# A change to a kernel

A Trainium2 kernel in raw Bass. Each change is traced through the code before it is run; then its result is given, and at the end why.

## The inputs

The reference program's inputs, by name, type and shape:

~~~text
x: float32 [1250, 1024]
src: int32 [21250]
dst: int32 [21250]
edge_type_8: int32 [21250]
L0_gnn_weight: float32 [8, 1024, 1024]
L0_gnn_root: float32 [1024, 1024]
L0_gnn_bias: float32 [1024]
L0_gnn_w_gate: float32 [2048, 1024]
L0_gnn_b_gate: float32 [1024]
L0_ffn_gate_w: float32 [8, 1024]
L0_ffn_w1: float32 [8, 1024, 256]
L0_ffn_w2: float32 [8, 256, 1024]
L0_ffn_w3: float32 [8, 1024, 256]
~~~

## The kernel

This version passes the check below. Parts that the changes do not touch are left out, as marked.

~~~python
import numpy as np
import concourse.bass as bass
from concourse import mybir
from contextlib import ExitStack
F32 = mybir.dt.float32
F32R = mybir.dt.float32r
BF16 = mybir.dt.bfloat16
I32 = mybir.dt.int32
U32 = mybir.dt.uint32
ALU = mybir.AluOpType
ACT = mybir.ActivationFunctionType
AX = mybir.AxisListType
P = 128
BANK = 512
EPS = 1e-5
GROUP = 2
def shapes(x, src, weight, w1, gate_w):
    s = {}
    s["N"], s["D"] = x.shape
    s["E"] = src.shape[0]
    s["R"] = weight.shape[0]
    s["X"], _, s["H"] = w1.shape
    s["NT"] = -(-s["N"] // P)
    s["NP"] = s["NT"] * P
    s["KC"] = s["D"] // P
    s["HC"] = s["H"] // P
    s["EFULL"] = s["E"] // P
    s["EREST"] = s["E"] - s["EFULL"] * P
    s["ECOLS"] = 168
    pad = GROUP * P
    groups = (s["E"] + s["NT"] * (pad - 1)) // pad
    s["ET"] = -(-groups // 2) * 2 * GROUP
    s["MT"] = (2 * s["N"] + s["X"] * (P - 1)) // P
    s["MTE"] = s["MT"] + s["MT"] % 2
    return s
def build_program(nc, x, src, dst, edge_type, weight, root, bias, w_gate, b_gate,
                  gate_w, w1, w2, w3, out):
    s = shapes(x, src, weight, w1, gate_w)
    N, D, R, X, H, NT, NP, KC, HC = (s[k] for k in ("N", "D", "R", "X", "H", "NT", "NP", "KC", "HC"))
    E, EFULL, EREST, ECOLS, ET, MT, MTE = (
# ... lines 41 to 51 stand in the diff
        class Zone:
            def __init__(self, start, length):
                self.at, self.end, self.start = start, start + length, start
            def put(self, name, shape, dt):
                n = size[dt] * int(np.prod(shape[1:]))
                n = -(-n // 32) * 32
                assert self.at + n <= self.end, (name, self.at + n - self.end)
                t = nc.alloc_sbuf_tensor_at(name, shape, dt, offset=self.at)
                self.at += n
                return t
        KB = 1024
        base = -(-nc.sbuf_base // 32) * 32
        LIMIT = nc.sbuf_base + nc.sbuf_bytes_remaining
        keep = Zone(base, 13 * KB // 2)
        OFF_T = base + 13 * KB // 2
        OFF_STAGE = OFF_T + 80 * KB
        OFF_YOUT = OFF_STAGE + 8 * KB
        OFF_W0 = OFF_YOUT + 8 * KB
        OFF_W1 = OFF_W0 + 32 * KB
        OFF_END = OFF_W1 + 32 * KB
        ident = keep.put("ident", [P, P], F32)
        iota = keep.put("iota", [P, 257], F32)
        lanes = keep.put("lanes", [P, 1], F32)
        mean = keep.put("mean", [P, NT], F32)
        rstd = keep.put("rstd", [P, NT], F32)
        edge_row = keep.put("edge_row", [P, ET], I32)
        edge_dst = keep.put("edge_dst", [P, ET], F32)
        edge_key = keep.put("edge_key", [P, ET], I32)
        edge_w = keep.put("edge_w", [P, ET], F32)
        tile_block = keep.put("tile_block", [P, ET], I32)
        tri = keep.put("tri", [P, P], BF16)
        ones = keep.put("ones", [P, P], BF16)
        acc = nc.alloc_sbuf_tensor_at("acc", [P, NT * D], F32, offset=OFF_END)
        def dram(name, shape, dt=F32):
            return nc.dram_tensor(name, shape, dt, kind="Internal").ap()
        Y = dram("Y", (R * NP, D))
        YX = dram("YX", (2, NP, D))
        INV = dram("INV", (KEYS, 1))
# ... lines 90 to 104 left out
        place_lo = z2.put("place_lo", [P, ECOLS], F32)
        place_hi = z2.put("place_hi", [P, ECOLS], F32)
        val_src = z2.put("val_src", [P, ECOLS], F32)
        val_dst = z2.put("val_dst", [P, ECOLS], F32)
        key_hi = z2.put("key_hi", [P, ECOLS], F32)
        key_lo = z2.put("key_lo", [P, ECOLS], F32)
        blk_base = z2.put("blk_base", [P, NT], F32)
        z2t = Zone(z2.at, LIMIT - z2.at)
        onehot = z2t.put("onehot", [P, NT, ECOLS], BF16)
        before = z2t.put("before", [P, NT, ECOLS], F32)
        within = z2t.put("within", [P, 3 * ECOLS], F32)
        ones_f = z2t.put("ones_f", [P, ECOLS], F32)
        edge_tmp = z2t.put("edge_tmp", [P, ECOLS], I32)
        dlo = z2t.put("dlo", [P, ECOLS], F32)
        blk = z2t.put("blk", [P, ECOLS], F32)
        typ = z2t.put("typ", [P, ECOLS], F32)
        posf = z2t.put("posf", [P, ECOLS], F32)
        src_i = z2t.put("src_i", [P, ECOLS], I32)
        dst_i = z2t.put("dst_i", [P, ECOLS], I32)
        typ_i = z2t.put("typ_i", [P, ECOLS], I32)
# ... lines 125 to 129 left out
        stat = z2t.put("stat", [P, NT, 2, 6], F32)
        aggr = z2t.put("aggr", [P, NT, 2], F32)
        tmp10 = z2t.put("tmp10", [P, 4, NT], F32)
        def x_tile(j):
            return x_first[:, j] if j < XA else x_last[:, j - XA]
        LN_GROUPS = ((0, 1), (1, 2), (2, 3), (3, 4), (4, 6), (6, 8), (8, NT))
        xin = [sem(f"x_loaded{j}") for j in range(NT)]
        edges_set, edges_in = sem("edges_set"), sem("edges_in")
        consts = sem("consts_ready")
        onehot_ready, totals_done, totals_read, tri_done, tri_read = (
            sem("block_onehot_ready"), sem("column_totals_done"), sem("column_totals_read"),
            sem("ranks_done"), sem("ranks_read"))
        pad_set = sem("pad_rows_set")
        norm_ready, tr_done, hi_done, lo_done = (
            sem("norm_ready"), sem("transposed"), sem("xhi_written"), sem("xlo_written"))
        var_ready, sqrt_ready = sem("var_ready"), sem("sqrt_ready")
        groups = [list(range(a, min(a + 3, NT))) for a in range(0, NT, 3)]
        stage = nc.alloc_sbuf_tensor_at("w_stage", [P, 2, 2, HALF], F32, offset=OFF_STAGE)
        w_early = nc.alloc_sbuf_tensor_at("w_early", [P, 2, 2, HALF], F32, offset=OFF_YOUT)
        yout = nc.alloc_sbuf_tensor_at("y_out", [P, 4, HALF], F32, offset=OFF_YOUT)
        whi = [nc.alloc_sbuf_tensor_at(f"whi{h}", [P, KC, HALF], F32R, offset=o)
               for h, o in enumerate((OFF_W0, OFF_W1))]
        wlo = [nc.alloc_sbuf_tensor_at(f"wlo{h}", [P, KC, HALF], F32R, offset=o + 16 * KB)
# ... lines 153 to 158 stand in the diff
        oh_val = z2b.put("oh_val", [P, CPQ, 2, ET], F32R)
        oh_khi = z2b.put("oh_khi", [P, CPQ, KHI], BF16)
        oh_klo = z2b.put("oh_klo", [P, CPQ, 256], BF16)
        placed = z2b.put("placed", [P, 2, ET], F32)
        placed_i = z2b.put("placed_i", [P, 3, ET], I32)
        tfl = z2b.put("tfl", [P, 4, ET], F32)
        inv = z2b.put("inv", [KHI, 256], F32)
        YB, PLACE_BANK, COUNT_BANK = 4, psum[6], psum[7]
        w_in = [sem(f"w_stage_loaded{i}") for i in range(2)]
        early_in = [sem(f"w_early_loaded{i}") for i in range(2)]
        def staged(r, h, q):
            if isinstance(r, int) and (r, h) == (0, 0):
                return (stage[:, q], w_in[q], 16) if q < 2 else (w_early[:, q - 2], early_in[q - 2], 16)
            return stage[:, q % 2], w_in[q % 2], 16 * (r * 4 + h * 2 + q // 2)
        w_hi, w_lo = sem("w_hi_written"), sem("w_lo_written")
        y_ready, y_evac = sem("y_ready"), sem("y_evacuated")
        y_out = [sem(f"y_stored{i}") for i in range(YB)]
        cols_ready, cols_used = sem("onehots_ready"), sem("onehots_used")
        acc_set, inv_ready, inv_out, key_ready, w_gathered = (
            sem("acc_set"), sem("inv_ready"), sem("inv_stored"), sem("keys_ready"), sem("edge_w_gathered"))
        RANK_AFTER = ((0, NT - 1), (1, 3))
        FIRST_SPLITS, FIRST_LOADS = (3, 5, 7, 8), (4, 6, 8, 9)
        def w_rows(w, q, h):
            return w[2 * q * P:(2 * q + 2) * P, h * HALF:(h + 1) * HALF].rearrange("(k p) n -> p k n", p=P)
        with nc.Block() as block:
            @block.sync
            def _(sp):
                def load(r, h, q, first=False):
                    n = r * 8 + h * 4 + q
                    if not first:
                        sp.wait_ge(w_lo, n - 1)
                    w = (weight[bass.ds(r, 1)].rearrange("a k n -> (a k) n") if not isinstance(r, int)
                         else root if r == R else weight[r])
                    place, arrived, _ = staged(r, h, q)
                    sp.dma_start(place, w_rows(w, q, h)).then_inc(arrived, 16)
                def store(r, h, j):
                    m = r * 2 * NT + h * NT + j
                    sp.wait_ge(y_evac, m + 1)
                    sp.dma_start(Y[bass.ds(r * NP + j * P, P), h * HALF:(h + 1) * HALF],
                                 yout[:, (h * NT + j) % YB]).then_inc(y_out[(h * NT + j) % YB], 16)
                def load_x(*tiles):
                    for j in tiles:
                        if j == NT - 1:
                            sp.wait_ge(pad_set, 1)
                        sp.dma_start(x_tile(j)[:rows(j)], x[j * P:j * P + rows(j), :]).then_inc(xin[j], 16)
                load_x(0)
# ... lines 205 to 226 left out
                with sp.Fori(1, R - 1) as r:
                    relation(r)
                relation(R - 1, last=True)
                for i in range(YB):
                    sp.wait_ge(y_out[i], 16 * (R * 2 * NT // YB))
            @block.scalar
            def _(act):
# ... lines 234 to 281 left out
                with act.Fori(1, R - 1) as r:
                    relation(r)
                relation(R - 1)
            @block.vector
            def _(dve):
# ... lines 287 to 291 left out
                def columns(r, part, first=False):
                    if not first:
                        dve.wait_ge(cols_used, (r - 1) * 8 + part)
                    for i in range(CPQ):
                        c = (r - 1) * 8 * CPQ + part * CPQ + i
                        at = bass.ds(c, 1)
                        v.tensor_scalar(oh_lo[:, i], iota[:, 0:P], place_lo[:, at], None, ALU.is_equal)
                        v.tensor_scalar(oh_val[:, i, 0], iota[:, 0:ET], place_hi[:, at], val_src[:, at],
                                        ALU.is_equal, ALU.mult)
                        v.tensor_scalar(oh_val[:, i, 1], iota[:, 0:ET], place_hi[:, at], val_dst[:, at],
                                        ALU.is_equal, ALU.mult)
                        v.tensor_scalar(oh_khi[:, i], iota[:, 0:KHI], key_hi[:, at], None, ALU.is_equal)
                        ins = v.tensor_scalar(oh_klo[:, i], iota[:, 0:256], key_lo[:, at], None, ALU.is_equal)
                    ins.then_inc(cols_ready, 1)
                def edge_places():
# ... lines 307 to 313 left out
                    for j in range(NT):
                        ins = v.tensor_scalar(onehot[:, j, :], blk[:], float(j), None, ALU.is_equal)
# ... lines 316 to 318 left out
                    step(v.tensor_scalar(dlo[:], dlo[:], 1.0, float(R), ALU.add, ALU.mult))
                    step(v.tensor_tensor(val_dst[:], dlo[:], typ[:], ALU.add))
# ... lines 321 to 324 left out
                    step(v.scalar_tensor_tensor(key_lo[:], dlo[:], float(R), typ[:], ALU.mult, ALU.add))
                    for g, js in enumerate(groups):
                        dve.wait_ge(totals_done, g + 1)
                        for n, j in enumerate(js):
                            step(v.tensor_tensor_scan(before[:, j, :], ones_f[:], psum[4 + g][:, n * ECOLS:(n + 1) * ECOLS],
                                                      0.0, ALU.mult, ALU.add))
                            step(v.tensor_copy(cnt_f[:, 0, j:j + 1], before[:, j, ECOLS - 1:ECOLS]))
                            ins = v.tensor_tensor(before[:, j, :], before[:, j, :],
                                                  psum[4 + g][:, n * ECOLS:(n + 1) * ECOLS], ALU.subtract)
                            step(ins)
                    shift = (GROUP * P).bit_length() - 1
                    step(v.tensor_scalar(cnt_i[:, 0, :], cnt_f[:, 0, :], float(GROUP * P - 1), None, ALU.add))
# ... lines 337 to 339 left out
                    step(v.tensor_tensor_scan(cnt_f[:, 2, :], ones_f[:, 0:NT], cnt_f[:, 1, :], 0.0, ALU.mult, ALU.add))
# ... lines 341 to 343 left out
                    for g, js in enumerate(groups):
                        dve.wait_ge(tri_done, g + 1)
                        w = len(js) * ECOLS
                        step(v.tensor_tensor(within[:, :w], psum[4 + g][:, :w],
                                             before[:, js[0]:js[-1] + 1, :].rearrange("p j c -> p (j c)"), ALU.add))
                        for n, j in enumerate(js):
                            cut = within[:, n * ECOLS:(n + 1) * ECOLS]
                            step(v.scalar_tensor_tensor(cut, cut, blk_base[:, j:j + 1], onehot[:, j, :],
                                                        ALU.add, ALU.mult))
                            step(v.tensor_tensor(posf[:], posf[:], cut, ALU.add))
# ... lines 354 to 365 left out
                def normalize(g):
                    a, b = LN_GROUPS[g]
                    for j in range(a, b):
                        dve.wait_ge(xin[j], 16)
                        v.bn_stats(stat[:, j, 0, :], x_tile(j)[:, 0:HALF])
                        step1(v.bn_stats(stat[:, j, 1, :], x_tile(j)[:, HALF:D]))
                        step1(v.bn_aggr(aggr[:, j, :], stat[:, j, :, :].rearrange("p a b -> p (a b)")))
                    v.tensor_scalar(tmp10[:, 0, a:b], aggr[:, a:b, 1], EPS, None, ALU.add).then_inc(var_ready, 1)
# ... lines 374 to 379 left out
                    step1(v.tensor_scalar(tmp10[:, 3, a:b], tmp10[:, 3, a:b], -0.5, 1.5, ALU.mult, ALU.add))
# ... lines 381 to 422 left out
                step(v.tensor_copy(placed[:], PLACE_BANK[:, 0:2 * ET].rearrange("p (a t) -> p a t", a=2)))
                step(v.tensor_scalar(inv[:], COUNT_BANK[0:KHI, 0:256], 1.0, None, ALU.max))
                v.reciprocal(inv[:], inv[:]).then_inc(inv_ready, 1)
                step(v.tensor_copy(placed_i[:, 0], placed[:, 1]))
                step(v.tensor_scalar(placed_i[:, 1], placed_i[:, 0], 3, None, ALU.arith_shift_right))
                step(v.tensor_copy(edge_dst[:], placed_i[:, 1]))
                step(v.tensor_scalar(placed_i[:, 2], placed_i[:, 0], R - 1, None, ALU.bitwise_and))
                step(v.tensor_copy(tfl[:, 0], placed_i[:, 2]))
                step(v.scalar_tensor_tensor(edge_row[:], tfl[:, 0], float(NP), placed[:, 0], ALU.mult, ALU.add))
                step(v.tensor_scalar(tfl[:, 1], iota[:, 0:ET], float(P), None, ALU.mult))
                step(v.memset(tfl[:, 2], 0.0))
                for j in range(1, NT):
                    step(v.scalar_tensor_tensor(tfl[:, 2], tfl[:, 1], blk_base[:, j:j + 1], tfl[:, 2],
                                                ALU.is_ge, ALU.add))
                step(v.tensor_copy(tile_block[:], tfl[:, 2]))
                step(v.scalar_tensor_tensor(tfl[:, 3], tfl[:, 2], float(P * R), placed[:, 1], ALU.mult, ALU.add))
                v.tensor_scalar(edge_key[:], tfl[:, 3], -float(R), 0.0, ALU.add, ALU.max).then_inc(key_ready, 1)
                with dve.Fori(1 + SORT_R, R - 1) as r:
                    relation(r, False)
                relation(R - 1, False)
            @block.gpsimd
            def _(pool):
                built = sem("built")
                nc.gpsimd.memset(ident[:], 0.0).then_inc(built, 1)
                nc.gpsimd.memset(tri[:], 1.0).then_inc(built, 1)
                pool.wait_ge(built, 2)
                nc.gpsimd.affine_select(out=ident[:], in_=ident[:], compare_op=ALU.not_equal, fill=1.0,
                                        base=0, pattern=[[-1, P]], channel_multiplier=1).then_inc(consts, 1)
                nc.gpsimd.affine_select(out=tri[:], in_=tri[:], compare_op=ALU.is_gt, fill=0.0,
                                        base=0, pattern=[[1, P]], channel_multiplier=-1).then_inc(consts, 1)
                nc.gpsimd.memset(ones[:], 1.0).then_inc(consts, 1)
                nc.gpsimd.iota(iota[:], pattern=[[1, 257]], base=0, channel_multiplier=0,
                               allow_small_or_imprecise_dtypes=True).then_inc(consts, 1)
                nc.gpsimd.iota(lanes[:], pattern=[[1, 1]], base=0, channel_multiplier=1,
                               allow_small_or_imprecise_dtypes=True).then_inc(consts, 1)
                pool.wait_ge(edges_set, 1)
                for tile, vec in ((src_i, src), (dst_i, dst), (typ_i, edge_type)):
                    pool.dma_start(tile[:, 0:EFULL], vec[0:EFULL * P].rearrange("(p c) -> p c", p=P)
                                   ).then_inc(edges_in, 16)
                    pool.dma_start(tile[0:EREST, EFULL:EFULL + 1],
                                   vec[EFULL * P:E].rearrange("(p c) -> p c", c=1)).then_inc(edges_in, 16)
                pool.wait_ge(inv_ready, 1)
                pool.dma_start(INV.rearrange("(a b) c -> a (b c)", b=256), inv[:]).then_inc(inv_out, 16)
# ... lines 466 to 471 stand in the diff
                for j in range(NT):
                    pool.dma_start(acc[:, j * D:(j + 1) * D], bias.partition_broadcast(P)).then_inc(acc_set, 16)
                pool.wait_ge(w_gathered, 16 * ET)
                pool.wait_ge(acc_set, 16 * NT)
            @block.tensor
            def _(pe):
                def product(r, h, j, first=False):
                    m = r * 2 * NT + h * NT + j
                    slot = (h * NT + j) % YB
                    if first and h == 0:
                        pe.wait_ge(lo_done, 2 * (j + 1))
                    if not (first and h * NT + j < YB):
                        pe.wait_ge(y_evac, m + 1 - YB)
                    at = slice(j * P, (j + 1) * P)
                    for k in range(KC):
                        if j == 0 and k % 2 == 0:
                            pe.wait_ge(w_lo, r * 8 + h * 4 + k // 2 + 1)
                        pe.matmul(psum[slot][:], xhi[:, k, at], whi[h][:, k], start=(k == 0), stop=False)
                        pe.matmul(psum[slot][:], xhi[:, k, at], wlo[h][:, k], start=False, stop=False)
                        ins = pe.matmul(psum[slot][:], xlo[:, k, at], whi[h][:, k], start=False, stop=(k == KC - 1))
                    ins.then_inc(y_ready, 1)
                def columns(r, part, first=False, last=False):
                    pe.wait_ge(cols_ready, (r - 1) * 8 + part + 1)
                    for i in range(CPQ):
                        a, z = first and i == 0, last and i == CPQ - 1
                        pe.matmul(PLACE_BANK[:, 0:2 * ET], oh_lo[:, i],
                                  oh_val[:, i].rearrange("p a t -> p (a t)"), start=a, stop=z, skip_group_check=True)
                        ins = pe.matmul(COUNT_BANK[0:KHI, 0:256], oh_khi[:, i], oh_klo[:, i],
                                        start=a, stop=z, skip_group_check=True)
                    ins.then_inc(cols_used, 1)
                def ranks(left, done):
                    pe.wait_ge(onehot_ready, 1)
                    for g, js in enumerate(groups):
                        pe.matmul(psum[4 + g][:, :len(js) * ECOLS], left[:],
# ... lines 506 to 516 left out
                        ins.then_inc(tr_done, 1)
                pe.wait_ge(consts, 5)
                turn(0)
                turn(1)
                def relation(r, sorts, start=False, first=False, last=False):
                    for h in range(2):
                        for j in range(NT):
                            product(r, h, j, start)
                            if start and h == 0 and j + 2 < NT:
                                turn(j + 2)
                            if start and (h, j) == RANK_AFTER[0]:
                                ranks(ones, totals_done)
                            if start and (h, j) == RANK_AFTER[1]:
                                pe.wait_ge(totals_read, 1)
                                ranks(tri, tri_done)
                            if sorts and j % 2 == 1 and j < 8:
                                part = 4 * h + j // 2
                                columns(r, part, first and part == 0, last and part == 7)
                relation(0, False, start=True)
                relation(1, True, first=True)
                with pe.Fori(2, SORT_R) as r:
                    relation(r, True)
                relation(SORT_R, True, last=True)
                with pe.Fori(1 + SORT_R, R) as r:
# ... lines 541 to 547 stand in the diff
        sel = Zone(OFF_YOUT + 4 * KB, 4 * KB).put("sel", [P, SR, P], F32R)
        LAG_SPLIT, LAG_OUT = 3, 4
        w_in = [sem(f"w3_stage_loaded{i}") for i in range(2)]
        w_hi, w_lo, w_free = sem("w3_hi_written"), sem("w3_lo_written"), sem("w3_half_used")
        y_ready, y_evac = sem("y3_ready"), sem("y3_evacuated")
        y_out = [sem(f"y3_stored{i}") for i in range(2)]
        g_in = [sem(f"rows_gathered{i}") for i in range(GR)]
        sel_ready, g_hi, g_lo, g_used, acc_done = (
            sem("sel_ready"), sem("rows_hi"), sem("rows_lo"), sem("edge_tiles_used"), sem("pairs_accumulated"))
        def steps():
            half, t, later = NT * KC, 0, {}
            for c in range(4 * half):
                g, j, k = c // half, c % half // KC, c % KC
                yield "product", g, c % half
                if (c + 1 - KC) * ET // (4 * half - KC) > t:
                    yield "edges", t
                    t += 1
                if j == NT - 1 and k % 2 == 1 and g < 3:
                    later.setdefault(c + LAG_SPLIT, []).append(("split", g + 1, k // 2))
                if k == KC - 1:
                    later.setdefault(c + LAG_OUT, []).append(("evacuate", g, j))
                yield from later.pop(c, [])
            for c in sorted(later):
                yield from later[c]
        with nc.Block() as block:
            @block.sync
            def _(sp):
                def load(g, q):
                    n = 4 * (g - 1) + q
                    if n >= 2:
                        sp.wait_ge(w_lo, n - 1)
                    w = root if g < 2 else w_gate[D:2 * D, :]
                    sp.dma_start(stage[:, q % 2], w_rows(w, q, g % 2)).then_inc(w_in[q % 2], 16)
                for g in range(4):
                    for j in range(NT):
                        if j == 2 and g == 0:
                            load(1, 0)
                            load(1, 1)
                        if j == 2 and g == 3:
                            sp.wait_ge(w_lo, 12)
                            for q in (0, 1):
                                sp.dma_start(stage[:, q], w_rows(w_gate, q, 0)).then_inc(w_in[q], 16)
                        if j == NT - 1 and g < 3:
                            load(g + 1, 2)
                            load(g + 1, 3)
                        sp.wait_ge(y_evac, g * NT + j + 1)
                        sp.dma_start(YX[g // 2, j * P:(j + 1) * P, (g % 2) * HALF:(g % 2 + 1) * HALF],
                                     yout[:, j % 2]).then_inc(y_out[j % 2], 16)
                    if g < 2:
                        load(g + 2, 0)
                        load(g + 2, 1)
                for i in range(2):
# ... lines 600 to 617 stand in the diff
                    act.wait_ge(w_in[q % 2], 16 * (2 * (g - 1) + q // 2 + 1))
                    if q < 3:
                        act.wait_ge(w_free, 3 * (g - 1) + q + 1)
                    else:
                        act.wait_ge(y_ready, g * NT)
                    nc.scalar.activation(whi[0][:, 2 * q:2 * q + 2, :], stage[:, q % 2], ACT.Copy).then_inc(w_hi, 1)
                def edges_hi(t):
                    act.wait_ge(g_in[t % GR], 16 * (t // GR + 1))
                    if t >= HR:
                        act.wait_ge(g_used, t - HR + 1)
                    nc.scalar.activation(ghi[:, t % HR], gath[:, t % GR], ACT.Copy,
                                         scale=edge_w[:, t:t + 1]).then_inc(g_hi, 1)
                def evacuate(g, j):
                    act.wait_ge(y_ready, g * NT + j + 1)
                    if g * NT + j >= 2:
                        act.wait_ge(y_out[j % 2], 16 * (g * (NT // 2) + j // 2))
                    nc.scalar.activation(yout[:, j % 2], psum[j % 2][:], ACT.Copy).then_inc(y_evac, 1)
                for what, *n in steps():
                    if what == "edges":
                        edges_hi(*n)
                    elif what == "split":
                        split_hi(*n)
                    elif what == "evacuate":
                        evacuate(*n)
            @block.vector
            def _(dve):
                v = nc.vector
                def split_lo(g, q):
# ... lines 646 to 651 stand in the diff
                                           ghi[:, t % HR].bitcast(F32), ALU.mult, ALU.subtract).then_inc(g_lo, 1)
                def accumulate(n):
                    block_of = dve.value_load(tile_block[0:1, n * GROUP:n * GROUP + 1], min_val=0, max_val=NT - 1)
# ... lines 655 to 670 stand in the diff
                    accumulate(n)
            @block.tensor
            def _(pe):
                def product(g, j, k):
                    if k == 0 and g * NT + j >= 2:
                        pe.wait_ge(y_evac, g * NT + j - 1)
                    if g and j == 0 and k % 2 == 0:
                        pe.wait_ge(w_lo, 4 * (g - 1) + k // 2 + 1)
                    at = slice(j * P, (j + 1) * P)
                    pe.matmul(psum[j % 2][:], xhi[:, k, at], whi[0][:, k], start=(k == 0), stop=False)
                    pe.matmul(psum[j % 2][:], xhi[:, k, at], wlo[0][:, k], start=False, stop=False)
                    ins = pe.matmul(psum[j % 2][:], xlo[:, k, at], whi[0][:, k], start=False, stop=(k == KC - 1))
                    if k == KC - 1:
                        ins.then_inc(y_ready, 1)
                    elif j == NT - 1 and k % 2 == 1:
                        ins.then_inc(w_free, 1)
                def edges(t):
# ... lines 688 to 694 stand in the diff
                        bank = psum[2 + 2 * (n % 3) + c]
                        cols = slice(c * BANK, (c + 1) * BANK)
                        pe.matmul(bank[:], sel[:, t % SR], ghi[:, t % HR, cols], start=start, stop=False)
                        ins = pe.matmul(bank[:], sel[:, t % SR], glo[:, t % GR, cols], start=False, stop=stop)
                    ins.then_inc(g_used, 1)
                for what, *n in steps():
                    if what == "product":
                        product(n[0], n[1] // KC, n[1] % KC)
                    elif what == "edges":
                        edges(*n)
        wghi = nc.alloc_sbuf_tensor_at("wghi", [P, KC, D], F32R, offset=OFF_T)
        wglo = nc.alloc_sbuf_tensor_at("wglo", [P, KC, D], F32R, offset=OFF_T + 32 * KB)
        za, zb, zc = (Zone(OFF_T + 64 * KB, 16 * KB), Zone(OFF_YOUT, OFF_W1 - OFF_YOUT),
                      Zone(OFF_W1, OFF_END - OFF_W1))
        zd = Zone(after_acc, LIMIT - after_acc)
        uhi = za.put("uhi", [P, 2, D], F32R)
        ulo = za.put("ulo", [P, 2, D], F32R)
        u = zb.put("u", [P, 2, D], F32)
        xr = zb.put("xr", [P, 2, D], F32)
        zg = zb.put("zg", [P, 2, D], F32)
        th = zb.put("th", [P, 2, D], F32)
        xn = zb.put("xn", [P, 2, D], F32)
        x1 = zc.put("x1", [P, 2, D], F32)
# ... lines 718 to 721 left out
        gw_t = zd.put("gw_t", [P, KC, X], F32)
# ... lines 723 to 727 left out
        wg_early = [nc.alloc_sbuf_tensor_at(f"wg_early{i}", [P, 2, HALF], F32, offset=zc.start + 4 * KB * i)
# ... lines 729 to 746 left out
        with nc.Block() as block:
            @block.sync
            def _(sp):
# ... lines 750 to 767 left out
                sp.dma_start(gw_rows[0:X, :], gate_w).then_inc(small_in, 16)
# ... lines 769 to 794 left out
            def _(pool):
                pool.wait_ge(rows_in, 16)
                for j in range(NT):
# ... lines 798 to 802 left out
                    nc.gpsimd.tensor_tensor(zg[:, i], zg[:, i], bgate_b[:], ALU.add).then_inc(bg_done, 1)
                    nc.gpsimd.tensor_tensor(xr[:, i], xr[:, i], xn[:, i], ALU.add).then_inc(sum_done, 1)
            @block.scalar
            def _(act):
                def split_hi(n):
# ... lines 808 to 810 left out
                    nc.scalar.activation(wghi[:, 2 * q:2 * q + 2, h * HALF:(h + 1) * HALF], place,
                                         ACT.Copy).then_inc(w_hi, 1)
                def u_part(j):
                    for g in range(2):
# ... lines 815 to 817 left out
                        nc.scalar.activation(uhi[:, j % 2, g * BANK:(g + 1) * BANK], psum[g][:],
# ... lines 819 to 837 left out
                nc.scalar.activation(gw_t[:], psum[7][:, 0:KC * X].rearrange("p (k e) -> p k e", e=X),
# ... lines 839 to 847 left out
            def _(dve):
                v = nc.vector
                step = chain(dve)
                def split_lo(n):
                    h, q = n // 4, n % 4
                    dve.wait_ge(w_hi, n + 1)
                    at = (slice(None), slice(2 * q, 2 * q + 2), slice(h * HALF, (h + 1) * HALF))
                    v.tensor_tensor(wglo[at], wg_staged(n)[0], wghi[at].bitcast(F32), ALU.subtract).then_inc(w_lo, 1)
                def make_u(j):
                    dve.wait_ge(r_in[j % 2], 16 * (j // 2 + 1))
                    v.tensor_tensor(u[:, j % 2], u[:, j % 2], acc[:, j * D:(j + 1) * D], ALU.add).then_inc(u_done, 1)
                def u_low(j):
                    for g in range(2):
                        dve.wait_ge(uhi_done, 2 * j + g + 1)
                        at = (slice(None), j % 2, slice(g * BANK, (g + 1) * BANK))
# ... lines 863 to 868 left out
                def finish(j):
                    i = j % 2
                    dve.wait_ge(bg_done, j + 1)
                    for c in range(2):
                        dve.wait_ge(z_done, 2 * j + c + 1)
                        ins = v.tensor_tensor(zg[:, i, c * BANK:(c + 1) * BANK], psum[2 + 2 * i + c][:],
                                              zg[:, i, c * BANK:(c + 1) * BANK], ALU.add)
# ... lines 876 to 884 left out
                    v.tensor_tensor(x1[:, i], xr[:, i], th[:, i], ALU.add).then_inc(x1_done, 1)
                    dve.wait_ge(x1_done, j + 1)
                    v.bn_stats(st2[:, 0, :], x1[:, i, 0:HALF])
                    step(v.bn_stats(st2[:, 1, :], x1[:, i, HALF:D]))
                    step(v.bn_aggr(ag2[:], st2[:].rearrange("p a b -> p (a b)")))
                    v.tensor_scalar(rs[:, 0:1], ag2[:, 1:2], EPS, -0.5, ALU.add, ALU.mult)
                    step(v.tensor_scalar(rs[:, 1:2], ag2[:, 1:2], EPS, None, ALU.add))
                    step(v.tensor_scalar(rs_i[:, 0:1], rs[:, 1:2].bitcast(I32), 1, None, ALU.arith_shift_right))
                    step(v.tensor_scalar(rs_i[:, 1:2], rs_i[:, 0:1], -1.0, float(0x5F3759DF), ALU.mult, ALU.add))
                    y = rs_i[:, 1:2].bitcast(F32)
                    for n in range(3):
                        step(v.scalar_tensor_tensor(rs[:, 2:3], y, rs[:, 0:1], y, ALU.mult, ALU.mult))
                        step(v.scalar_tensor_tensor(rs[:, 3:4], rs[:, 2:3], 1.5, y, ALU.add, ALU.mult))
# ... lines 898 to 920 left out
            def _(pe):
# ... lines 922 to 935 left out
                def gate(j, c):
# ... lines 937 to 940 left out
                    for k in range(KC):
                        if j == 0 and k % 2 == 0:
                            pe.wait_ge(w_lo, 4 * c + k // 2 + 1)
                        at, cols = slice(k * P, (k + 1) * P), slice(c * BANK, (c + 1) * BANK)
                        bank = psum[2 + 2 * i + c]
                        pe.matmul(bank[:], uhi[:, i, at], wghi[:, k, cols], start=(k == 0), stop=False)
                        pe.matmul(bank[:], uhi[:, i, at], wglo[:, k, cols], start=False, stop=False)
                        ins = pe.matmul(bank[:], ulo[:, i, at], wghi[:, k, cols], start=False, stop=(k == KC - 1))
                    ins.then_inc(z_done, 1)
                def logits(j):
                    pe.wait_ge(tx_evac, 2 * (j + 1))
                    pe.wait_ge(gwt_evac, 1)
                    for k in range(KC):
                        ins = pe.matmul(LOGITS[:, j * X:(j + 1) * X], xn2t[:, k], gw_t[:, k],
# ... lines 955 to 958 left out
                for k in range(KC):
                    ins = pe.transpose(psum[7][:, k * X:(k + 1) * X], gw_rows[0:X, k * P:(k + 1) * P], ident[0:X, 0:X])
# ... lines 961 to 975 left out
        lg = z5.put("lg", [P, NT, X], F32)
        pr = z5.put("pr", [P, NT, X], F32)
# ... lines 978 to 982 left out
        oh_e = z5.put("oh_e", [P, X, C2], BF16)
        bef = z5.put("bef", [P, X, C2], F32)
        wit = z5.put("wit", [P, X, C2], F32)
        ce = z5.put("ce", [P, 4, X], F32)
        ce_i = z5.put("ce_i", [P, 2, X], I32)
# ... lines 988 to 1005 left out
        first_tile = z5.put("first_tile", [P, X], I32)
# ... lines 1007 to 1017 left out
        GX = 4
# ... lines 1019 to 1026 left out
        assert 16 * C2 * MTE <= 24 * KB
# ... lines 1028 to 1046 left out
        assert HC == 2 and 2 * H == BANK
        score_ready, out_stored = sem("scores_placed"), sem("out_stored")
        with nc.Block() as block:
            @block.sync
            def _(sp):
                for e in range(X):
# ... lines 1053 to 1067 left out
            def _(pool):
                nc.gpsimd.iota(tok_f[:], pattern=[[P, NT]], base=1, channel_multiplier=1,
                               allow_small_or_imprecise_dtypes=True).then_inc(rt_iota, 1)
                pool.wait_ge(rt_idx, 1)
                def gather(i):
                    if i >= GX:
                        pool.wait_ge(xt_done, 2 * (i - GX + 1))
                    nc.gpsimd.indirect_dma_start(
                        out=xg[:, i % GX], out_offset=None, in_=XN2,
                        in_offset=bass.IndirectOffsetOnAxis(ap=tok_i[:, i:i + 1], axis=0)).then_inc(xg_in[i % GX], 16)
# ... lines 1078 to 1087 left out
                def add_out(i):
# ... lines 1089 to 1092 left out
                    nc.gpsimd.indirect_dma_start(
                        out=X1, out_offset=bass.IndirectOffsetOnAxis(ap=add_i[:, i:i + 1], axis=0),
                        in_=ye[:, i % 2], in_offset=None, compute_op=ALU.add).then_inc(ye_out[i % 2], 16)
# ... lines 1096 to 1108 left out
            def _(act):
# ... lines 1110 to 1112 left out
                def hi_x(i):
# ... lines 1114 to 1116 left out
                    for g in range(2):
                        act.wait_ge(xt_done, 2 * i + g + 1)
                        a.activation(xthi[:, s, g * BANK:(g + 1) * BANK], psum[2 + g][:], ACT.Copy).then_inc(xt_hi, 1)
                def lo_x(i):
                    s = i % 2
                    for g in range(2):
                        act.wait_ge(xt_left, 2 * i + g + 1)
                        a.activation(xtlo[:, s, g * BANK:(g + 1) * BANK], psum[2 + g][:], ACT.Copy).then_inc(xt_lo, 1)
# ... lines 1125 to 1143 left out
                def evacuate(i):
                    s = i % 2
                    for c in range(2):
# ... lines 1147 to 1154 left out
                        a.activation(ye[:, s, c * BANK:(c + 1) * BANK], psum[5 + c][:], ACT.Copy,
# ... lines 1156 to 1172 left out
            def _(dve):
# ... lines 1174 to 1177 left out
                step(v.tensor_reduce(red[:, 0, :], LOGITS[:, 0:NT * X].rearrange("p (j e) -> p j e", e=X), AX.X, ALU.max))
                v.tensor_tensor(lg[:], LOGITS[:, 0:NT * X].rearrange("p (j e) -> p j e", e=X),
                                red[:, 0, :].unsqueeze(2).to_broadcast([P, NT, X]), ALU.subtract).then_inc(rt_lg, 1)
                dve.wait_ge(rt_exp, 1)
                step(v.tensor_reduce(red[:, 1, :], pr[:], AX.X, ALU.add))
                step(v.reciprocal(red[:, 2, :], red[:, 1, :]))
                step(v.tensor_tensor(pr[:], pr[:], red[:, 2, :].unsqueeze(2).to_broadcast([P, NT, X]), ALU.mult))
# ... lines 1185 to 1191 left out
                step(v.tensor_scalar(past[:, 0:1], lanes[:], float(LASTP), float(X), ALU.is_ge, ALU.mult))
                step(v.tensor_scalar(sel_f[:, NT - 1, :], sel_f[:, NT - 1, :], past[:, 0:1], None, ALU.add))
                for e in range(X):
                    ins = v.tensor_scalar(oh_e[:, e, :], flat(sel_f[:]), float(e), None, ALU.is_equal)
# ... lines 1196 to 1198 left out
                TOT = psum[4][:, 0:X * C2].rearrange("p (e c) -> p e c", e=X)
                for e in range(X):
                    ins = v.tensor_tensor_scan(bef[:, e, :], ones_e[:], TOT[:, e, :], 0.0, ALU.mult, ALU.add)
# ... lines 1202 to 1204 left out
                step(v.tensor_scalar(ce_i[:, 0, :], ce[:, 0, :], float(P - 1), None, ALU.add))
                step(v.tensor_scalar(ce_i[:, 1, :], ce_i[:, 0, :], 7, 7, ALU.arith_shift_right, ALU.logical_shift_left))
                step(v.tensor_copy(ce[:, 1, :], ce_i[:, 1, :]))
                step(v.tensor_tensor_scan(ce[:, 2, :], ones_e[:, 0:X], ce[:, 1, :], 0.0, ALU.mult, ALU.add))
                step(v.tensor_tensor(ce[:, 3, :], ce[:, 2, :], ce[:, 1, :], ALU.subtract))
                step(v.tensor_scalar(te[:, 0, :], iota[:, 0:MTE], float(P), None, ALU.mult))
                step(v.memset(te[:, 1, :], 0.0))
                for e in range(1, X):
                    step(v.scalar_tensor_tensor(te[:, 1, :], te[:, 0, :], ce[:, 3, e:e + 1], te[:, 1, :],
                                                ALU.is_ge, ALU.add))
# ... lines 1215 to 1218 left out
                step(v.tensor_tensor(wit[:], bef[:], psum[5][:, 0:X * C2].rearrange("p (e c) -> p e c", e=X), ALU.add))
                step(v.tensor_tensor(wit[:], wit[:], ce[:, 3, :].unsqueeze(2).to_broadcast([P, X, C2]), ALU.add))
                step(v.tensor_tensor(wit[:], wit[:], oh_e[:], ALU.mult))
                step(v.tensor_reduce(pos[:], wit[:].rearrange("p e c -> p c e"), AX.X, ALU.add))
                step(v.tensor_scalar(past[:, 1:2], past[:, 0:1], float(P * 256 // X), None, ALU.mult))
                step(v.tensor_scalar(pos[:, C2 - 2:C2], pos[:, C2 - 2:C2], past[:, 1:2], None, ALU.add))
# ... lines 1225 to 1230 left out
                step(v.tensor_copy(tok_c[:], tok_f[:].unsqueeze(2).to_broadcast([P, NT, 2])))
                step(v.tensor_copy(sc[:, 0], top[:, :, 0:2]))
                v.tensor_tensor(sc[:, 1], top[:, :, 0:2], sc[:, 0].bitcast(F32), ALU.subtract)
                step(v.tensor_tensor(tile_hot[:], iota[:, 0:MTE].unsqueeze(1).to_broadcast([P, C2, MTE]),
                                     p_hi[:].unsqueeze(2).to_broadcast([P, C2, MTE]), ALU.is_equal))
                for n, val in enumerate((tok_c[:], sc[:, 0].bitcast(F32), sc[:, 1].bitcast(F32))):
                    v.tensor_tensor(place_val[:, :, n], tile_hot[:],
                                    flat(val).unsqueeze(2).to_broadcast([P, C2, MTE]), ALU.mult)
                for c in range(C2):
                    v.tensor_scalar(poh_lo[:, c], iota[:, 0:P], p_lo[:, c:c + 1], None,
                                    ALU.is_equal).then_inc(rt_poh, 1)
                dve.wait_ge(rt_tok, 1)
                step(v.tensor_scalar(tok_s[:], psum[7][:, 0:MTE], -1.0, 0.0, ALU.add, ALU.max))
                v.tensor_copy(tok_i[:], tok_s[:]).then_inc(rt_idx, 1)
                step(v.tensor_copy(score[:, 1], psum[7][:, 2 * MTE:3 * MTE]))
                step(v.tensor_scalar(lane_row[:], lanes[:], float(NP + 1), None, ALU.add))
                step(v.tensor_tensor(score[:, 0], psum[7][:, MTE:2 * MTE], score[:, 1], ALU.add))
                step(v.tensor_scalar(add_s[:, 0], psum[7][:, 0:MTE], 0.5, lane_row[:], ALU.is_lt, ALU.mult))
                step(v.scalar_tensor_tensor(add_s[:, 1], psum[7][:, 0:MTE], -1.0, add_s[:, 0], ALU.add, ALU.add))
                v.tensor_copy(add_i[:], add_s[:, 1]).then_inc(score_ready, 1)
                v.tensor_scalar(minus[:], ident[:], -1.0, None, ALU.mult).then_inc(minus_ready, 1)
                for e in range(X):
# ... lines 1253 to 1271 left out
            def _(pe):
                pe.wait_ge(rt_oh, 1)
                pe.matmul(psum[4][:, 0:X * C2], ones[:], oh_e[:].rearrange("p e c -> p (e c)"),
                          start=True, stop=True).then_inc(rt_tot, 1)
                pe.matmul(psum[5][:, 0:X * C2], tri[:], oh_e[:].rearrange("p e c -> p (e c)"),
# ... lines 1277 to 1282 left out
                def expert_of(i):
                    return pe.value_load(tile_expert[0:1, i:i + 1], min_val=0, max_val=X - 1)
# ... lines 1285 to 1297 left out
                def less_hi_x(i):
                    s = i % 2
                    for g in range(2):
                        pe.wait_ge(xt_hi, 2 * i + g + 1)
                        pe.matmul(psum[2 + g][:], minus[:], xthi[:, s, g * BANK:(g + 1) * BANK], start=False,
# ... lines 1303 to 1307 left out
                def hidden(i, c, expert, slot):
# ... lines 1309 to 1315 left out
                    for k in range(4 * c, 4 * c + 4):
                        at = slice(k * P, (k + 1) * P)
                        w_hi = w13hi[:, bass.ds(slot, 1), k].rearrange("p a n -> p (a n)")
                        w_lo = w13lo[:, bass.ds(slot, 1), k].rearrange("p a n -> p (a n)")
# ... lines 1320 to 1333 left out
                def outputs(i, expert, slot):
# ... lines 1335 to 1337 left out
                    for c in range(2):
                        if i >= 1:
                            pe.wait_ge(ye_evac[c], i)
                        cols = slice(c * BANK, (c + 1) * BANK)
                        for k in range(HC):
                            at = slice(k * P, (k + 1) * P)
                            w_hi = w2hi[:, bass.ds(slot, 1), k, cols].rearrange("p a n -> p (a n)")
                            w_lo = w2lo[:, bass.ds(slot, 1), k, cols].rearrange("p a n -> p (a n)")
# ... lines 1346 to 1392 left out
~~~

## The check

Each version is built for the chip and then run in the instruction-level simulator with its race detector on. The run must end, and the outputs must be finite and agree with the reference within bounds. A version can fail by a data race, a semaphore race, a deadlock, NaN or inf, wrong values, a read of memory that it has not written, or a refusal by the build. The simulator fills memory that was never written with NaN and refuses most reads of bytes that still belong to an earlier tile. The race detector takes semaphore waits and drains, with what follows from them, as order. Queue order serves between TensorE's matmuls and transposes, except in the row-tile case below; on another engine it does not order a compute instruction's write after an earlier compute instruction's read, whatever the distance. It also counts as data races, when nothing orders them, two engines on one PSUM bank and 32-partition quadrant, reads included; two matmuls from different row tiles of one tiling mode into one bank and quadrant; and two Pool instructions in which different Q7 cores both read or both write the same 16 partitions, the cores being counted from each operand's start partition. A wait on an engine's compute instruction covers its earlier compute instructions. Most reads of SBUF or PSUM bytes last written under another tensor's name are refused, padding included.

## Change 1, to the kernel above

~~~diff
--- before.py
+++ after.py
@@ -41,11 +41,12 @@
         s[k] for k in ("E", "EFULL", "EREST", "ECOLS", "ET", "MT", "MTE"))
     LASTP = N - (NT - 1) * P
     HALF = D // 2
-    assert ECOLS >= EFULL + (EREST > 0) and HALF == BANK and D == 1024 and R == 8 and X == 8
+    assert ET % 4 == 0 and ECOLS >= EFULL + (EREST > 0) and HALF == BANK and D == 1024 and R == 8 and X == 8
     KEYS = NP * R
     KHI = KEYS // 256
     with ExitStack() as ctx:
-        psum = [ctx.enter_context(nc.psum_tensor(f"bank{i}", [P, BANK], F32)) for i in range(8)]
+        banks = ctx.enter_context(nc.psum_tensor("banks", [P, 8 * BANK], F32))
+        psum = [banks[:, i * BANK:(i + 1) * BANK] for i in range(8)]
         def sem(name):
             return ctx.enter_context(nc.semaphore(name))
         size = {F32: 4, F32R: 4, BF16: 2, I32: 4, U32: 4}
@@ -153,6 +154,7 @@
                for h, o in enumerate((OFF_W0, OFF_W1))]
         z2b = Zone(z2.at, LIMIT - z2.at)
         CPQ = 7
+        W_FLIGHT = 2
         SORT_R = ECOLS // (8 * CPQ)
         assert SORT_R * 8 * CPQ == ECOLS
         oh_lo = z2b.put("oh_lo", [P, CPQ, P], F32R)
@@ -466,6 +468,8 @@
                 pool.wait_ge(inv_out, 16)
                 pool.wait_ge(key_ready, 1)
                 for t in range(ET):
+                    if t >= W_FLIGHT:
+                        pool.wait_ge(w_gathered, 16 * (t - W_FLIGHT + 1))
                     nc.gpsimd.indirect_dma_start(
                         out=edge_w[:, t:t + 1], out_offset=None, in_=INV,
                         in_offset=bass.IndirectOffsetOnAxis(ap=edge_key[:, t:t + 1], axis=0)).then_inc(w_gathered, 16)
@@ -541,7 +545,7 @@
                     relation(r, False)
         z3 = Zone(OFF_W1, OFF_END - OFF_W1)
         after_acc = OFF_END + 4 * NT * D
-        GR, HR, SR = 5, 3, 4
+        GR, HR, SR, SG = 5, 3, 8, 4
         gath = z3.put("gathered", [P, GR, D], F32)
         glo = nc.alloc_sbuf_tensor_at("glo", [P, GR, D], F32R, offset=z3.start)
         ghi = z3.put("ghi", [P, HR, D], F32R)
@@ -600,18 +604,12 @@
                     sp.wait_ge(y_out[i], 16 * 2 * NT)
             @block.gpsimd
             def _(pool):
-                for t in range(ET + 1):
-                    if t < ET:
-                        if t >= GR:
-                            pool.wait_ge(g_used, t - GR + 1)
-                        nc.gpsimd.indirect_dma_start(
-                            out=gath[:, t % GR], out_offset=None, in_=Y,
-                            in_offset=bass.IndirectOffsetOnAxis(ap=edge_row[:, t:t + 1], axis=0)).then_inc(g_in[t % GR], 16)
-                    if t:
-                        if t - 1 >= SR:
-                            pool.wait_ge(g_used, t - SR)
-                        nc.gpsimd.tensor_scalar(sel[:, (t - 1) % SR], iota[:, 1:P + 1], edge_dst[:, t - 1:t], None,
-                                                ALU.is_equal).then_inc(sel_ready, 1)
+                for t in range(ET):
+                    if t >= GR:
+                        pool.wait_ge(g_used, t - GR + 1)
+                    nc.gpsimd.indirect_dma_start(
+                        out=gath[:, t % GR], out_offset=None, in_=Y,
+                        in_offset=bass.IndirectOffsetOnAxis(ap=edge_row[:, t:t + 1], axis=0)).then_inc(g_in[t % GR], 16)
             @block.scalar
             def _(act):
                 def split_hi(g, q):
@@ -646,6 +644,14 @@
                     dve.wait_ge(w_hi, 4 * (g - 1) + q + 1)
                     v.tensor_tensor(wlo[0][:, 2 * q:2 * q + 2, :], stage[:, q % 2],
                                     whi[0][:, 2 * q:2 * q + 2, :].bitcast(F32), ALU.subtract).then_inc(w_lo, 1)
+                def places(n):
+                    if SG * (n + 1) > SR:
+                        dve.wait_ge(g_used, SG * (n + 1) - SR)
+                    at = SG * n % SR
+                    v.tensor_tensor(sel[:, at:at + SG],
+                                    iota[:, 1:P + 1].unsqueeze(1).to_broadcast([P, SG, P]),
+                                    edge_dst[:, SG * n:SG * (n + 1)].unsqueeze(2).to_broadcast([P, SG, P]),
+                                    ALU.is_equal).then_inc(sel_ready, 1)
                 def edges_lo(t):
                     dve.wait_ge(g_hi, t + 1)
                     v.scalar_tensor_tensor(glo[:, t % GR], gath[:, t % GR], edge_w[:, t:t + 1],
@@ -655,16 +661,19 @@
                     dve.wait_ge(g_used, GROUP * (n + 1))
                     if n:
                         dve.wait_ge(acc_done, n)
-                    for c in range(2):
-                        at = bass.ds(block_of * D + c * BANK, BANK)
-                        ins = v.tensor_tensor(acc[:, at], acc[:, at], psum[2 + 2 * (n % 3) + c][:], ALU.add)
-                    ins.then_inc(acc_done, 1)
+                    at = bass.ds(block_of * D, D)
+                    v.tensor_tensor(acc[:, at], acc[:, at], banks[:, (2 + 2 * (n % 3)) * BANK:(4 + 2 * (n % 3)) * BANK],
+                                    ALU.add).then_inc(acc_done, 1)
+                places(0)
+                places(1)
                 for what, *n in steps():
                     if what == "edges":
                         t = n[0]
                         edges_lo(t)
                         if t >= HR and (t - HR) % GROUP == GROUP - 1:
                             accumulate((t - HR) // GROUP)
+                        if t % SG == 2 and SR <= t + 2 < ET:
+                            places((t + 2) // SG)
                     elif what == "split":
                         split_lo(*n)
                 for n in range((ET - HR) // GROUP, ET // GROUP):
@@ -688,7 +697,7 @@
                     n = t // GROUP
                     if n >= 3 and t % GROUP == 0:
                         pe.wait_ge(acc_done, n - 2)
-                    pe.wait_ge(sel_ready, t + 1)
+                    pe.wait_ge(sel_ready, t // SG + 1)
                     pe.wait_ge(g_lo, t + 1)
                     start, stop = t % GROUP == 0, t % GROUP == GROUP - 1
                     for c in range(2):
~~~

### Trace

1. The diff, hunk by hunk.
- Assert gains `ET % 4 == 0`. The eight PSUM tensors become one, `banks` [P, 8*512] F32, and `psum[i]` becomes a slice of it.
- `W_FLIGHT = 2` is added.
- The `edge_w` gather loop on Pool gains an intermediate wait on `w_gathered`.
- `SR` goes from 4 to 8, and `SG = 4` is new; `sel` becomes [P, 8, P].
- Pool loses the `sel` tensor_scalar and its `g_used` wait; the `edge_row` gathers stay.
- DVE gains `places(n)`, which writes `sel` four slots at a time and increments `sel_ready` once.
- `accumulate` becomes one tensor_tensor over two banks. `places(0)` and `places(1)` are put before the DVE loop and later calls in it.
- PE waits `sel_ready >= t // SG + 1`.

2. PSUM tensor. 8*512*4 = 16384 bytes per partition is exactly the eight banks. Slice i starts at byte 2048*i, a bank start. Later uses such as `psum[slot][:]`, `psum[4 + g][:, :w]` and `COUNT_BANK[0:KHI, 0:256]` slice an access pattern again, which `x_tile(j)[:, 0:HALF]` also does on SBUF. Each matmul output is still at most 512 columns in one bank, and `PLACE_BANK`/`COUNT_BANK` are still banks 6 and 7. Nothing moves between banks.

3. ET. `s["ET"] = -(-groups // 2) * 2 * GROUP` with GROUP 2 is a multiple of 4, so the assert holds and the last `places` covers whole slots.

4. The gather loop in the first block. Lines: `if t >= W_FLIGHT: pool.wait_ge(w_gathered, 16 * (t - W_FLIGHT + 1))`, then an indirect DMA with `.then_inc(w_gathered, 16)`.
- t=0: issued without a wait. t=1: issued without a wait. Two gathers are now in flight, both incrementing `w_gathered`, and nothing has waited on either.
- t=2: the wait is for 16. The increments issued so far total 32. Is it certain that the 16 come from gather 0? Nothing holds gather 1 back until gather 0 has completed; both are only issued in order on Pool.
- The Trainium skill's DMA page says that a DMA runs on up to 16 engines, each posting its own +1, and that two DMAs in flight sharing one semaphore let a threshold be passed by a mix of the two. It advises one semaphore per in-flight slot. It also says that nothing orders DMAs across the 16 engines.
- So at t=2 the value 16 can come from gather 0, from gather 1, or from parts of both. At t=3 the wait is 32, with gathers 0, 1 and 2 issued for a total of 48; the same ambiguity holds. At t=ET-1 the wait is 16*(ET-2) out of 16*(ET-1) issued. Every one of these waits is one short of the total.

5. Does any other wait separate the two gathers? Before the loop come `pool.wait_ge(inv_out, 16)` and `pool.wait_ge(key_ready, 1)`; inside the loop there is only the new wait. The printed loop body has no drain. Only the closing `pool.wait_ge(w_gathered, 16 * ET)` is unambiguous, because it asks for the whole total. In the version before, that was the printed wait on this semaphore. The data is safe: `edge_w[:, t:t + 1]` columns are disjoint and the final wait covers all of them. The finding concerns the semaphore alone: different increments can meet the wait.

6. Do other printed DMA semaphores carry the same ambiguity, which would suggest that it is accepted? `g_in[t % GR]` is one per slot, and a slot's next gather waits for `g_used`, hence after the earlier one was consumed. `w_in[q % 2]` is one per stage slot, with `sp.wait_ge(w_lo, n - 1)` before reuse. For the first relation, separate `early_in` semaphores exist for the third and fourth loads. `y_out[j % 2]` is gated by the evacuation that waits for the previous store. `acc_set` is waited at its full total 16*NT. All of these keep one DMA in flight per intermediate threshold; `w_gathered` now does not.

7. `sel` space: 8*128*4 = 4096 bytes in a Zone of `4 * KB` starting at OFF_YOUT + 4 KB, ending at OFF_YOUT + 8 KB = OFF_W0. It fits exactly. The upper 4 KB held `y_out` slots 2 and 3 of the first block, whose stores SP waits for with `sp.wait_ge(y_out[i], ...)` at that block's end.

8. `places`, slots and waits. n=0 writes slots 0..3, n=1 writes 4..7; 4*2 > 8 is false, so neither waits. At t=6: `t % SG == 2` and 8 <= 8, so `places(2)` waits g_used >= 4 and writes slots 0..3. Slots 0..3 were read by tiles 0..3, and g_used = 4 means that tile 3's last matmul is complete, covering earlier ones. That PE read followed a wait on `sel_ready`, so the overwrite is also after the first DVE write. At t=10, `places(3)` waits g_used >= 8 and writes 4..7. The last call is at t=ET-6 with n = ET/4-1; t=ET-2 fails `t + 2 < ET`.

9. Could `places` deadlock? At t=6, `accumulate(1)` has already waited g_used >= 4, so the new wait is met. For tile 4, PE needs sel_ready >= 2, given before the loop. For tile 8 it needs 3, given after edges_lo(6), which needs only PE tiles up to 3. No cycle.

10. Operands of `places`: iota slice [P,4,128] with a repeated middle dim and `edge_dst` [P,4] repeated on the inner dim, both F32 in SBUF from partition 0; the same form builds `tile_hot`. `edge_dst` and `iota` were written in the first block under these names. Slots t%8 read by PE match at = 4n%8.

11. `accumulate`. n=0 reads bank columns 2*512..4*512, n=2 reads banks 6 and 7, n=3 is back at 2 and 3. One PSUM input and one SBUF input is legal, and the skill's advanced page allows reading several PSUM banks in one instruction. Offset max (NT-1)*D plus D equals acc's width. PE waits acc_done >= n-2 before reusing a bank pair, and DVE waits g_used >= 2(n+1), so both banks are quiet. One increment per call keeps `acc_done` counts right.

12. Weighing. The single fault is step 4: from t=2 the Pool wait on `w_gathered` has two gathers outstanding on one semaphore and asks for one gather's worth. It stands on every schedule, since no ordering exists between the two completions, and it comes in the first block, before the rest of the changed code. Deadlock, slot reuse and PSUM use in the second block close. The forecast is a semaphore race reported at the gather of `edge_w`; the remaining doubt is whether the detector treats completions of one queue as ordered, though the stated rules give queue order only to TensorE.

Verdict before the run: it fails with a semaphore race (chance of passing: 14 in 100).

### Result

The version failed with a semaphore race.

~~~text
SemaphoreRace: Pool (I-3002) waits for semaphore $144 edge_w_gathered >= 16, which can be met by Pool (I-2996) (incremented it to 16) and also by Pool (I-2999) (incremented it to 32): on hardware the wait may pass after either.
~~~

## Trying a fix

Step 4 found it: I-3002 is the wait at t=2 for `w_gathered` >= 16, and gathers 0 (I-2996, to 16) and 1 (I-2999, to 32) are both outstanding on semaphore $144. Each in-flight slot needs its own semaphore, which keeps the two-gather limit.

~~~diff
--- before.py
+++ after.py
@@ -178,5 +178,6 @@
         cols_ready, cols_used = sem("onehots_ready"), sem("onehots_used")
         acc_set, inv_ready, inv_out, key_ready, w_gathered = (
-            sem("acc_set"), sem("inv_ready"), sem("inv_stored"), sem("keys_ready"), sem("edge_w_gathered"))
+            sem("acc_set"), sem("inv_ready"), sem("inv_stored"), sem("keys_ready"),
+            [sem(f"edge_w_gathered{i}") for i in range(W_FLIGHT)])
         RANK_AFTER = ((0, NT - 1), (1, 3))
         FIRST_SPLITS, FIRST_LOADS = (3, 5, 7, 8), (4, 6, 8, 9)
@@ -470,11 +471,12 @@
                 for t in range(ET):
                     if t >= W_FLIGHT:
-                        pool.wait_ge(w_gathered, 16 * (t - W_FLIGHT + 1))
+                        pool.wait_ge(w_gathered[t % W_FLIGHT], 16 * (t // W_FLIGHT))
                     nc.gpsimd.indirect_dma_start(
                         out=edge_w[:, t:t + 1], out_offset=None, in_=INV,
-                        in_offset=bass.IndirectOffsetOnAxis(ap=edge_key[:, t:t + 1], axis=0)).then_inc(w_gathered, 16)
+                        in_offset=bass.IndirectOffsetOnAxis(ap=edge_key[:, t:t + 1], axis=0)).then_inc(w_gathered[t % W_FLIGHT], 16)
                 for j in range(NT):
                     pool.dma_start(acc[:, j * D:(j + 1) * D], bias.partition_broadcast(P)).then_inc(acc_set, 16)
-                pool.wait_ge(w_gathered, 16 * ET)
+                for i in range(W_FLIGHT):
+                    pool.wait_ge(w_gathered[i], 16 * len(range(i, ET, W_FLIGHT)))
                 pool.wait_ge(acc_set, 16 * NT)
             @block.tensor
~~~

Before gather t, its semaphore has received increments only from t // W_FLIGHT earlier gathers, and the wait asks for all of them. The next increment is issued after that wait. The two closing waits together cover all ET gathers. New risks are one more semaphore against the limit, a left-out line that uses `w_gathered` as a single semaphore, and a fault in the second block that the first message hid. Steps 8 to 11 hold, so passing is likely. Chance of passing: 86 in 100.

The patched version passed the check.

The run confirms that one semaphore per in-flight gather removes the race and that nothing else in the change fails the check; no chip run of the patched version is shown. The patch cures the fault: each intermediate wait now asks for the whole sum issued on its semaphore, so gather t does wait for gather t - 2. Nothing of the change is given up. The cost is one more semaphore and one more closing wait.

## Why change 1 failed

The deciding rule is the one that the Trainium skill's DMA page gives and the check applies: with two DMAs in flight on one semaphore, a threshold below the issued total does not say which of them has landed. Before the change, the closing wait for `16 * ET` asked for the full total, with no throttle in the loop.

Only the checker objects here. The ambiguous wait merely limits how many gathers are in flight: the `edge_w` columns are disjoint, and the closing wait still asks for the whole sum. No chip run of the failing version is shown.

The trace in hindsight. The forecast was right, and step 4 decided it; its later trips recount correctly too. Step 5 rightly confined the fault to the semaphore. Step 12's clause that the fault comes before the rest of the changed code is loose, since the first block's matmuls already use the `banks` slices. The recounts of steps 7 to 9 also hold. The result settles step 12's doubt: completions of Pool gathers are not taken as ordered. No second fault showed, and the patched version leaves `places`, `banks` and the two-bank `accumulate` untouched.

To carry over. When a throttle is added to a loop of DMAs that share one semaphore, compare each intermediate wait with the total that may already be issued. If that total is larger, the wait is ambiguous unless the increments beyond the awaited count are ordered after the counted ones have arrived. Where they are not, use one semaphore per slot or wait for the whole sum.
